# Housekeeping of the semaphore table and of the builder's signature: the Vector-engine ordering semaphores join the common name list

A Trainium2 kernel in raw Bass, reviewed for correctness before it was run.

## The reference

~~~python
import numpy as np
import jax
import jax.numpy as jnp
def _softmax(x, axis=-1):
    return jax.nn.softmax(x, axis=axis)
def _gelu(x):
    return jax.nn.gelu(x, approximate=True)
def _silu(x):
    return jax.nn.silu(x)
def _sigmoid(x):
    return jax.nn.sigmoid(x)
def _layernorm(x, axis=-1, eps=1e-05):
    m = jnp.mean(x, axis=axis, keepdims=True)
    v = jnp.var(x, axis=axis, keepdims=True)
    return (x - m) / jnp.sqrt(v + eps)
def _scatter_add(tgt, idx, src, axis=0):
    return tgt.at[idx].add(src)
def _segment_sum(src, seg, n):
    return jax.ops.segment_sum(src, seg, n)
kernel_name = 'mk_vit_tower_cls_d1_tok_img1024_r4_669928'
def setup_inputs(seed: int=0):
    np.random.seed(seed)
    _w = jnp.asarray
    def _rec_inputs():
        import jax
        import jax.numpy as jnp
        _rk = jax.random.key(seed)
        x = -0.000392918 + 0.999932 * jax.random.normal(jax.random.fold_in(_rk, 1), (32, 256, 256, 1), jnp.float32)
        cls_tok = 0.02 * jax.random.normal(jax.random.fold_in(_rk, 5), (1, 1, 256), jnp.float32)
        return (x, cls_tok)
    x, cls_tok = _rec_inputs()
    def _L0_tok_setup():
        import jax, jax.numpy as jnp
        import numpy as np
        INV_SQRT2 = 0.7071067811865476
        LEVEL = 3
        def _split(x, axis):
            ax = axis % x.ndim
            sl0 = [slice(None)] * x.ndim
            sl0[ax] = slice(0, None, 2)
            sl1 = [slice(None)] * x.ndim
            sl1[ax] = slice(1, None, 2)
            x0, x1 = (x[tuple(sl0)], x[tuple(sl1)])
            return ((x0 + x1) * INV_SQRT2, (x0 - x1) * INV_SQRT2)
        def _merge(lo, hi, axis):
            ax = axis % lo.ndim
            e = (lo + hi) * INV_SQRT2
            o = (lo - hi) * INV_SQRT2
            s = jnp.stack([e, o], axis=ax + 1)
            shape = list(lo.shape)
            shape[ax] *= 2
            return s.reshape(shape)
        def _dwt2(x):
            lo, hi = _split(x, -1)
            a, h = _split(lo, -2)
            v, d = _split(hi, -2)
            return (a, h, v, d)
        def _idwt2(a, h, v, d):
            lo = _merge(a, h, -2)
            hi = _merge(v, d, -2)
            return _merge(lo, hi, -1)
        key = jax.random.key(seed)
        ks = jax.random.split(key, 8)
        B, H, W = (16, 256, 256)
        x = jax.random.normal(ks[0], (B, H, W, 1), dtype=jnp.float32)
        na = H // 8 * (W // 8)
        n2 = H // 4 * (W // 4)
        n1 = H // 2 * (W // 2)
        scale = 0.02
        Wa = jax.random.normal(ks[1], (na, 1), dtype=jnp.float32) * scale
        ba = jnp.zeros((1,), jnp.float32)
        Wd1 = jax.random.normal(ks[2], (3 * na, 3), dtype=jnp.float32) * scale
        bd1 = jnp.zeros((3,), jnp.float32)
        Wd2 = jax.random.normal(ks[3], (3 * n2, 3), dtype=jnp.float32) * scale
        bd2 = jnp.zeros((3,), jnp.float32)
        Wd3 = jax.random.normal(ks[4], (3 * n1, 3), dtype=jnp.float32) * scale
        bd3 = jnp.zeros((3,), jnp.float32)
        return {'x': x, 'Wa': Wa, 'ba': ba, 'Wd1': Wd1, 'bd1': bd1, 'Wd2': Wd2, 'bd2': bd2, 'Wd3': Wd3, 'bd3': bd3}
    _L0_tok_all = _L0_tok_setup()
    _L0_tok_in = {k: v for k, v in _L0_tok_all.items() if k in ('Wa', 'ba', 'Wd1', 'bd1', 'Wd2', 'bd2', 'Wd3', 'bd3')}
    del _L0_tok_all
    def _L0_attn_setup():
        import jax, jax.numpy as jnp
        import numpy as np
        INF = 1000000000.0
        D = 256
        key = jax.random.key(seed)
        k_enc, k_r = jax.random.split(key)
        encoding = jax.random.normal(k_enc, (8, 512, D), dtype=jnp.float32)
        R = jax.random.normal(k_r, (D, D), dtype=jnp.float32) / D
        return {'encoding': encoding, 'R': R}
    _L0_attn_all = _L0_attn_setup()
    _L0_attn_in = {k: v for k, v in _L0_attn_all.items() if k in ('R',)}
    del _L0_attn_all
    def _L0_ffn_setup():
        import jax, jax.numpy as jnp
        import numpy as np
        EMBED_DIM = 256
        MLP_RATIO = 4
        NUM_EXPERTS = 8
        CAPACITY = 1.0
        LN_EPS = 1e-05
        def _layernorm(y, gamma, beta):
            mu = jnp.mean(y, axis=-1, keepdims=True)
            var = jnp.mean(jnp.square(y - mu), axis=-1, keepdims=True)
            return (y - mu) * jax.lax.rsqrt(var + LN_EPS) * gamma + beta
        key = jax.random.key(seed)
        k0, k1, k2, k3, k4, k5 = jax.random.split(key, 6)
        d = EMBED_DIM
        dd = EMBED_DIM * MLP_RATIO
        n = NUM_EXPERTS
        x = jax.random.normal(k0, (4, 512, d), dtype=jnp.float32)
        gate_w = jax.random.normal(k1, (n, d), dtype=jnp.float32) * 0.02
        ln_gamma = jnp.ones((d,), dtype=jnp.float32)
        ln_beta = jnp.zeros((d,), dtype=jnp.float32)
        fc1s = jax.random.normal(k2, (n, dd, d), dtype=jnp.float32) * (1.0 / np.sqrt(d))
        b1s = jax.random.normal(k3, (n, dd), dtype=jnp.float32) * 0.02
        fc2s = jax.random.normal(k4, (n, d, dd), dtype=jnp.float32) * (1.0 / np.sqrt(dd))
        b2s = jax.random.normal(k5, (n, d), dtype=jnp.float32) * 0.02
        return {'x': x, 'gate_w': gate_w, 'ln_gamma': ln_gamma, 'ln_beta': ln_beta, 'fc1s': fc1s, 'b1s': b1s, 'fc2s': fc2s, 'b2s': b2s}
    _L0_ffn_all = _L0_ffn_setup()
    _L0_ffn_in = {k: v for k, v in _L0_ffn_all.items() if k in ('gate_w', 'ln_gamma', 'ln_beta', 'fc1s', 'b1s', 'fc2s', 'b2s')}
    del _L0_ffn_all
    return {'x': x, 'cls_tok': cls_tok, 'L0_tok_Wa': _L0_tok_in['Wa'], 'L0_tok_ba': _L0_tok_in['ba'], 'L0_tok_Wd1': _L0_tok_in['Wd1'], 'L0_tok_bd1': _L0_tok_in['bd1'], 'L0_tok_Wd2': _L0_tok_in['Wd2'], 'L0_tok_bd2': _L0_tok_in['bd2'], 'L0_tok_Wd3': _L0_tok_in['Wd3'], 'L0_tok_bd3': _L0_tok_in['bd3'], 'L0_attn_R': _L0_attn_in['R'], 'L0_ffn_gate_w': _L0_ffn_in['gate_w'], 'L0_ffn_ln_gamma': _L0_ffn_in['ln_gamma'], 'L0_ffn_ln_beta': _L0_ffn_in['ln_beta'], 'L0_ffn_fc1s': _L0_ffn_in['fc1s'], 'L0_ffn_b1s': _L0_ffn_in['b1s'], 'L0_ffn_fc2s': _L0_ffn_in['fc2s'], 'L0_ffn_b2s': _L0_ffn_in['b2s']}
def reference(x, cls_tok, L0_tok_Wa, L0_tok_ba, L0_tok_Wd1, L0_tok_bd1, L0_tok_Wd2, L0_tok_bd2, L0_tok_Wd3, L0_tok_bd3, L0_attn_R, L0_ffn_gate_w, L0_ffn_ln_gamma, L0_ffn_ln_beta, L0_ffn_fc1s, L0_ffn_b1s, L0_ffn_fc2s, L0_ffn_b2s):
    import jax
    import jax.numpy as jnp
    def _L0_tok_ref(x, Wa, ba, Wd1, bd1, Wd2, bd2, Wd3, bd3):
        import jax, jax.numpy as jnp
        import numpy as np
        INV_SQRT2 = 0.7071067811865476
        LEVEL = 3
        def _split(x, axis):
            ax = axis % x.ndim
            sl0 = [slice(None)] * x.ndim
            sl0[ax] = slice(0, None, 2)
            sl1 = [slice(None)] * x.ndim
            sl1[ax] = slice(1, None, 2)
            x0, x1 = (x[tuple(sl0)], x[tuple(sl1)])
            return ((x0 + x1) * INV_SQRT2, (x0 - x1) * INV_SQRT2)
        def _merge(lo, hi, axis):
            ax = axis % lo.ndim
            e = (lo + hi) * INV_SQRT2
            o = (lo - hi) * INV_SQRT2
            s = jnp.stack([e, o], axis=ax + 1)
            shape = list(lo.shape)
            shape[ax] *= 2
            return s.reshape(shape)
        def _dwt2(x):
            lo, hi = _split(x, -1)
            a, h = _split(lo, -2)
            v, d = _split(hi, -2)
            return (a, h, v, d)
        def _idwt2(a, h, v, d):
            lo = _merge(a, h, -2)
            hi = _merge(v, d, -2)
            return _merge(lo, hi, -1)
        img = x[..., 0]
        B = img.shape[0]
        details = []
        cur = img
        for _ in range(LEVEL):
            cur, h, v, d = _dwt2(cur)
            details.append((h, v, d))
        aw = jax.nn.sigmoid(cur.reshape(B, -1) @ Wa + ba)
        rec = cur * aw[:, :, None]
        det_params = [(Wd1, bd1), (Wd2, bd2), (Wd3, bd3)]
        for (h, v, d), (Wd, bd) in zip(reversed(details), det_params):
            flat = jnp.stack([h, v, d], axis=1).reshape(B, -1)
            w = jax.nn.softmax(flat @ Wd + bd, axis=-1)
            rec = _idwt2(rec, h * w[:, 0, None, None], v * w[:, 1, None, None], d * w[:, 2, None, None])
        return rec
    def _L0_attn_ref(encoding, R):
        import jax, jax.numpy as jnp
        import numpy as np
        INF = 1000000000.0
        D = 256
        b, n, d = encoding.shape
        encR = jnp.einsum('bnd,de->bne', encoding, R)
        scores = jnp.einsum('bnd,bmd->bnm', encR, encoding)
        mask = jnp.where(jnp.tril(jnp.ones((n, n), dtype=bool)), 0.0, -INF).astype(scores.dtype)
        A = jax.nn.softmax(scores + mask, axis=2)
        return jnp.einsum('bnm,bmd->bnd', A, encoding)
    def _L0_ffn_ref(x, gate_w, ln_gamma, ln_beta, fc1s, b1s, fc2s, b2s):
        import jax, jax.numpy as jnp
        import numpy as np
        EMBED_DIM = 256
        MLP_RATIO = 4
        NUM_EXPERTS = 8
        CAPACITY = 1.0
        LN_EPS = 1e-05
        def _layernorm(y, gamma, beta):
            mu = jnp.mean(y, axis=-1, keepdims=True)
            var = jnp.mean(jnp.square(y - mu), axis=-1, keepdims=True)
            return (y - mu) * jax.lax.rsqrt(var + LN_EPS) * gamma + beta
        og_shape = x.shape
        d = og_shape[-1]
        xf = x.reshape(-1, d)
        bs = xf.shape[0]
        n = gate_w.shape[0]
        k = int(bs * CAPACITY) // n
        scores = xf @ gate_w.T
        scores = (jnp.tanh(scores) + 1.0) * 0.5
        vals, idx = jax.lax.top_k(scores.T, k)
        kept_w = vals.T
        flat_idx = idx.T.reshape(-1)
        y = xf[flat_idx].reshape(k, n, d)
        y = _layernorm(y, ln_gamma, ln_beta)
        h = jnp.einsum('knd,nfd->knf', y, fc1s) + b1s
        h = jax.nn.gelu(h, approximate=True)
        o = jnp.einsum('knf,ndf->knd', h, fc2s) + b2s
        o = o * kept_w[:, :, None]
        out = xf.at[flat_idx].add(o.reshape(k * n, d))
        return out.reshape(og_shape)
    h = _L0_tok_ref(x, L0_tok_Wa, L0_tok_ba, L0_tok_Wd1, L0_tok_bd1, L0_tok_Wd2, L0_tok_bd2, L0_tok_Wd3, L0_tok_bd3)
    h = jnp.concatenate([jnp.broadcast_to(cls_tok, (h.shape[0], 1, h.shape[2])), h], axis=1)
    h = h + _L0_attn_ref(_layernorm(h, axis=-1), L0_attn_R)
    h = h + _L0_ffn_ref(_layernorm(h, axis=-1), L0_ffn_gate_w, L0_ffn_ln_gamma, L0_ffn_ln_beta, L0_ffn_fc1s, L0_ffn_b1s, L0_ffn_fc2s, L0_ffn_b2s)
    return h
_drawn_inputs = setup_inputs
def setup_inputs(seed=0):
    import zlib
    import numpy as np
    out = dict(_drawn_inputs(seed))
    spreads = {'L0_tok_bd1': (0.0, 0.1),
     'L0_tok_bd2': (0.0, 0.1),
     'L0_tok_bd3': (0.0, 0.1),
     'L0_ffn_ln_gamma': (1.0, 0.2),
     'L0_ffn_ln_beta': (0.0, 0.1)}
    factors = {'L0_ffn_b1s': 8.0, 'L0_ffn_b2s': 6.067}
    for name, (base, spread) in spreads.items():
        noise = np.random.default_rng([zlib.crc32(name.encode()), seed]).standard_normal(out[name].shape)
        drawn = base * np.exp(spread * noise) if base else spread * noise
        out[name] = jnp.asarray(drawn.astype(out[name].dtype))
    for name, factor in factors.items():
        out[name] = (out[name] * factor).astype(out[name].dtype)
    return out
~~~

## The kernel before

This version passed the check below.

Parts that the change does not touch are left out, as marked.

~~~python
from contextlib import ExitStack
import concourse.bass as bass
from concourse import mybir
ALU = mybir.AluOpType
ACT = mybir.ActivationFunctionType
AX_X = mybir.AxisListType.X
F32 = mybir.dt.float32
F32R = mybir.dt.float32r
BF16 = mybir.dt.bfloat16
F16 = mybir.dt.float16
I32 = mybir.dt.int32
P = 128
NB = 32
NH = 2
D = 256
NT = 257
NE = 8
NF = 1024
KTOK = NB * NT // NE
NJ = 10
CG = 8
DG = D + NE
LEAF = 4
SLOTS = [P] * 8 + [KTOK - 8 * P]
CHUNKS = [(0, 3), (3, 6), (6, 9)]
TAIL_W = sum(SLOTS[6:])
EPS = 1e-5
MASKED = -1.0e9
PARTS = ((0, 0), (0, 1), (1, 0))
TESTS = 13
BITS = 26
CONST = {}
_at = 0
for _name, _n in [("ident", P), ("fwd", P), ("inv", P), ("same", P), ("before", P), ("causal", P),
                  ("sign", 3), ("slot", 9), ("batch", 1), ("diag", CG), ("pick", NJ), ("spread", 4 * P),
                  ("owner", 5), ("rep1", P), ("rep2", P), ("rep3", 2 * P)]:
    CONST[_name] = (_at, _at + _n)
    _at += _n
NCONST = _at
def build_program(nc, x, cls_tok, Wa, ba, Wd1, bd1, Wd2, bd2, Wd3, bd3, R, gate_w, gate_wT, gamma, beta,
                  fc1T, b1, fc2T, b2, b2T, const, out, debug=None):
    ctx = ExitStack()
    with ctx:
        def sb(name, shape, dt=F32):
            return ctx.enter_context(nc.sbuf_tensor(name, shape, dt))
        def sem(name):
            return ctx.enter_context(nc.semaphore(name))
        rows = nc.dram_tensor("rows", [NB * NT, DG], F32).ap()
        out_rows = out.rearrange("b t d -> (b t) d")
        bank = [ctx.enter_context(nc.psum_tensor(f"bank{i}", [P, 512], F32)) for i in range(8)]
        Zb, Hb, Tb, Rb, Sb, Pb, Ab0, Ab1 = bank
        Ab = [Ab0, Ab1]
        Lb = [bank[0], bank[1], bank[6]]
        RB = [{1: [bank[3 * h + k][:, 0:384] for k in range(3)], 3: [bank[3 * h + k][:, 384:480] for k in range(3)],
               2: [bank[6][:, 0:192], bank[6][:, 192:384], bank[7][:, 0:192]]} for h in range(NH)]
        RA = [bank[3 * h][:, 480:512] for h in range(NH)]
        C = sb("C", [P, NCONST])
        def cst(name):
            return C[:, CONST[name][0]:CONST[name][1]]
# ... lines 60 to 70 left out
        GL = sb("GL", [P, NB, NH, NE])
        GM = sb("GM", [P, NB, NH, NE])
        sd0 = sb("sd0", [P, NB, NH])
        dm = sb("dm", [P, NB, NH])
        GV = sb("GV", [P, NH, 2, 4, NB])
        V = sb("V", [P, 2, NT])
# ... lines 77 to 95 left out
        TB = sb("TB", [P, 2, NT + 3], BF16)
# ... lines 97 to 99 left out
        SM = sb("SM", [P, 9, 3])
# ... lines 101 to 115 left out
        def sb(name, shape, dt=F32):
            return phase.enter_context(nc.sbuf_tensor(name, shape, dt))
        BIG = sb("BIG", [P, NB * NH * D])
        XS = BIG[:, :].rearrange("p (h g b c) -> p h g b c", h=NH, b=NB, c=CG)
        ARENA = sb("ARENA", [P, 10816])
# ... lines 121 to 125 left out
        WP = cut(NH * D * NJ).rearrange("p (h c j) -> p h c j", h=NH, c=D)
# ... lines 127 to 136 left out
        Q = [cut(NH * D).rearrange("p (h c) -> p h c", h=NH) for _ in range(2)]
        Ex = [cut(NH * DG).rearrange("p (h c) -> p h c", h=NH) for _ in range(4)]
        ERT = [cut(2 * D).rearrange("p (c t) -> p c t", c=2) for _ in range(2)]
        PTS = [cut(384) for _ in range(2)]
        U = [cut(NH * DG).rearrange("p (h c) -> p h c", h=NH) for _ in range(2)]
# ... lines 142 to 147 left out
        ET = [sb(f"ET{i}", [P, 2, NT]) for i in range(2)]
# ... lines 149 to 151 left out
        ST = [sb(f"ST{i}", [P, 16]) for i in range(2)]
# ... lines 153 to 158 left out
        TUG = sb("TUG", [P, NB, NH, NE])
        TEG = sb("TEG", [P, NB, NH, NE])
        TST = sb("TST", [P, NB + 4, 16])
        LM = sb("LM", [CG * NJ, NB, CG])
# ... lines 163 to 168 left out
        CX = sb("CX", [P, DG])
# ... lines 170 to 173 left out
        cpw = sb("cpw", [P, 4])
        cgl = sb("cgl", [P, NE])
        phase.close()
        WH = [[ctx.enter_context(nc.sbuf_tensor(f"w{l}{'hl'[i]}{eh}", [P, k, n], F32R)) for i in range(2)]
              for l, k, n in ((1, 2, NF), (2, 8, D)) for eh in range(2)]
        w1s, w2s = WH[0:2], WH[2:4]
        hT = [[ctx.enter_context(nc.sbuf_tensor(f"h{'hl'[i]}{p}", [P, 8, 384], F32R)) for i in range(2)]
              for p in range(2)]
        yT = [None, None]
        yT[0] = ctx.enter_context(nc.sbuf_tensor("yh", [P, 2, 384], F32R))
        raw = ctx.enter_context(nc.sbuf_tensor("raw", [P, 2 * NF], F32))
        yT[1] = ctx.enter_context(nc.sbuf_tensor("yl", [P, 2, 384], F32R))
        yr = ctx.enter_context(nc.sbuf_tensor("yr", [P, 2, 384], F32))
        oT = ctx.enter_context(nc.sbuf_tensor("oT", [P, 2, TAIL_W], F32))
        hr = [ctx.enter_context(nc.sbuf_tensor(f"hr{i}", [P, 384], F32)) for i in range(2)]
        ob = [ctx.enter_context(nc.sbuf_tensor(f"ob{i}", [P, D], F32)) for i in range(3)]
        yg = [ctx.enter_context(nc.sbuf_tensor(f"yg{i}", [P, 9, DG], F32)) for i in range(2)]
        names = """ld_const ld_x0 ld_x1 ld_x2 ld_x3 ld_par ld_band0 ld_band1 ld_band2 ld_band3 ld_bias ld_cls cvt wp wp_part wp_v rep lg_mm lg_m lg_r z_mm z_c z_e bw_t bw_c w8_mm w8
            cls_d cls_p cls_a cls_t et0 cls_st cls_g zero
            xc xc_l z_done zw inv q h0 st0_b st0 var pow nrm hcE et et_ev er er_ev eg eg_ev sm nmax pexp pt pt_ev av u h1 rv
            st1_b st1 tug teg base yp tab base_st0 base_st1 yp_st0 yp_st1
            gt_c gt_t gt_v vt_st vsp_t vsp thr tc cn tk_c tk_mm
            ohd smm smc ixc ixd wld bld0 bld1 whi wlo hhi hlo yhi yr gat00 gat01 gat02 gat10 gat11 gat12 yt_t yt hmm hact om oadd omul omt oev obk scat0 scat1 scat2 idc""".split()
        s = {n: sem(n) for n in names}
        def after(eng, name, count):
            if not isinstance(count, int) or count > 0:
                eng.wait_ge(s[name], count)
        def apart(eng):
            eng.nop(nofuse=True)
        LAG = 4
        UNROLL = 4
        class Step:
            def __init__(self, i, k):
                self.n, self.p, self.r = i * UNROLL + k, k % 2, k % 4
                self.h = i * (UNROLL // 2) + k // 2
        HEAD, TAIL = 4, 28
        def steps(eng, emit):
            def images(i, k, bounded):
                return [Step(i, k)] + [Step(i, k + d) if not bounded or 0 <= k + d < NB else None
                                       for d in range(1, -LAG - 1, -1)]
            for k in range(HEAD):
# ... lines 215 to 258 left out
        def _(sp):
            sp.dma_start(C[:, :], const).then_inc(s["ld_const"], 16)
            for lv, W in ((1, Wd3), (3, Wd1), (2, Wd2)):
                rows_ = D >> lv
# ... lines 263 to 276 left out
            sp.dma_start(bet[:, :], beta).then_inc(s["ld_par"], 16)
            sp.dma_start(b1s[:, :, :], b1).then_inc(s["ld_par"], 16)
            sp.dma_start(b2c[:, :, :], b2T).then_inc(s["ld_par"], 16)
            after(sp, "cls_g", 1)
            cls_out = out.rearrange("b t d -> b (t d)")[:, 0:D]
            cls_rows = rows.rearrange("(b t) d -> b (t d)", b=NB)
            sp.dma_start(cls_out, cbs[0:NB, :]).then_inc(s["cls_st"], 16)
            sp.dma_start(cls_rows[:, 0:D], cyp[0:NB, :]).then_inc(s["cls_st"], 16)
            sp.dma_start(cls_rows[:, D:DG], vcls[0:NB, :]).then_inc(s["cls_st"], 16)
            out_img = out.rearrange("b t d -> b (t d)")
            rows_img = rows.rearrange("(b t) d -> b (t d)", b=NB)
# ... lines 288 to 296 left out
            def weights(el, eh, layer):
                q, e = el * 2 + eh, el + 4 * eh
                after(sp, "wlo", q * 2 + layer)
                if layer == 0:
                    sp.dma_start(raw[:, :], fc1T[bass.ds(e, 1), :, :].rearrange("e p c -> p (e c)"))\
                        .then_inc(s["wld"], 16)
                else:
                    sp.dma_start(raw[:, :], fc2T[bass.ds(e, 1), :, :].rearrange("e p c -> p (e c)"))\
                        .then_inc(s["wld"], 16)
                    after(sp, "oadd", (q - 1) * 6)
                    sp.dma_start(b2b[eh][:, :], b2[bass.ds(e, 1), :].partition_broadcast(P).rearrange("p e d -> p (e d)"))\
                        .then_inc(s[f"bld{eh}"], 16)
            sp.wait_ge(s["cls_g"], 1)
            weights(0, 0, 0)
            vt = rows_img[:, DG:].rearrange("b (h p e) -> p b h e", h=NH, p=P)[:, :, :, D:DG]
# ... lines 312 to 324 left out
        def _(po):
            g = nc.gpsimd
            g.memset(mhalf[:, :], -0.5).then_inc(s["zero"], 1)
            g.iota(iot[:, :], [[1, KTOK]], base=0, channel_multiplier=0, allow_small_or_imprecise_dtypes=True)\
                .then_inc(s["zero"], 1)
            po.wait_ge(s["cls_d"], 1)
            po.wait_ge(s["zero"], 1)
            g.tensor_tensor(cst8[:, 3:4], cst8[:, 2:3], mhalf[:, 0:1], ALU.pow).then_inc(s["cls_p"], 1)
            po.wait_ge(s["cls_d"], 2)
            g.tensor_tensor(cpw[:, 2:4], cpw[:, 0:2], mhalf[:, 0:2], ALU.pow).then_inc(s["cls_p"], 1)
            def columns(m):
                after(po, "xc", m.n)
# ... lines 337 to 362 left out
            def low(eh, q, layer):
                hi, lo = (w1s, w2s)[layer][eh]
                po.wait_ge(s["whi"], q * 2 + layer + 1)
                g.tensor_tensor(lo[:, :, :].rearrange("p a b -> p (a b)"), raw[:, :],
                                hi[:, :, :].rearrange("p a b -> p (a b)"), ALU.subtract).then_inc(s["wlo"], 1)
            low(0, 0, 0)
            low(0, 0, 1)
            tok = bass.IndirectOffsetOnAxis
            def gather(job):
                eh = job.eh
                for t, m in enumerate(SLOTS):
                    po.wait_ge(s["ixd"], job.q * 9 + t + 1)
                    apart(po)
                    g.indirect_dma_start(out=yg[eh][0:m, t, :], out_offset=None, in_=rows,
# ... lines 377 to 382 left out
                g.tensor_copy(sidx[eh][:, 0:8], idx[eh][:, 0:8])
                g.tensor_copy(sidx[eh][0:SLOTS[8], 8:9], idx[eh][0:SLOTS[8], 8:9]).then_inc(s["idc"], 1)
            def scatter(job):
                for t in range(job.t0, job.t1):
                    m = SLOTS[t]
                    po.wait_ge(s["omul"], job.q * 9 + t + 1)
                    if t == 0:
                        po.wait_ge(s["idc"], job.q + 1)
                        for r in range(3):
                            after(po, f"scat{r}", job.q * 48)
                    apart(po)
                    g.indirect_dma_start(out=out_rows, out_offset=tok(ap=sidx[job.eh][0:m, t:t + 1], axis=0),
                                         in_=ob[t % 3][0:m, :], in_offset=None, compute_op=ALU.add)\
                        .then_inc(s[f"scat{t % 3}"], 16)
            po.wait_ge(s["cls_st"], 48)
            for q in range(2):
                po.wait_ge(s[f"base_st{q}"], 16 * NB // 2)
# ... lines 400 to 411 left out
        def _(act):
# ... lines 413 to 417 left out
            A = nc.scalar
            for h in range(NH):
                for n, levels in enumerate(((1, 3), (2,))):
# ... lines 421 to 423 left out
                    last.then_inc(s["wp_v"], 1)
            act.wait_ge(s["cls_d"], 3)
            A.activation(cgl[:, :], cgl[:, :], ACT.Tanh).then_inc(s["cls_a"], 1)
            act.wait_ge(s["z_c"], 3)
            A.activation(z2[:, 1:NJ], z2[:, 1:NJ], ACT.Exp)
# ... lines 429 to 480 left out
            def high_rows(job):
                act.wait_ge(s["yr"], job.j + 1)
                after(act, "hmm", job.j * 8)
                A.activation(yT[0][:, :, 0:job.w], yr[:, :, 0:job.w], ACT.Copy).then_inc(s["yhi"], 1)
            act.wait_ge(s["gt_c"], 6)
            A.activation(GM[:, :, :, :], GL[:, :, :, :], ACT.Tanh).then_inc(s["gt_t"], 1)
            def emit(prev, cur, nxt, _tiles):
                if cur:
                    for f in range(8):
                        n = cur.j * 8 + f + 1
                        after(act, "hlo", n - 2)
                        act.wait_ge(s["hmm"], n)
                        apart(act)
                        A.activation(hr[f % 2][:, 0:cur.w], Lb[f % 3][:, 0:cur.w], ACT.Gelu_apprx_tanh,
                                     bias=b1s[:, bass.ds(cur.e, 1), f]).then_inc(s["hact"], 1)
                        act.wait_ge(s["hact"], n)
                        A.activation(hT[cur.p][0][:, f, 0:cur.w], hr[f % 2][:, 0:cur.w], ACT.Copy)\
                            .then_inc(s["hhi"], 1)
                if nxt:
                    high_rows(nxt)
                if cur and cur.q_next and cur.c != 1:
                    high(1 - cur.eh, cur.q + 1, cur.c // 2)
                if prev:
                    for t in range(prev.t0, prev.t1):
                        m = SLOTS[t]
                        if prev.c < 2:
                            act.wait_ge(s["oadd"], prev.q * 6 + t + 1)
                            src = ot[t % 2][0:m, :]
                        else:
                            act.wait_ge(s["obk"], prev.q + 1)
                            src = back_bank(t)[0:m, :]
                        after(act, f"scat{t % 3}", (prev.q * 3 + t // 3) * 16)
                        apart(act)
                        A.activation(ob[t % 3][0:m, :], src, ACT.Copy,
                                     scale=yg[prev.eh][0:m, t, bass.ds(prev.e + D, 1)]).then_inc(s["omul"], 1)
            act.wait_ge(s["xc"], NB)
            high(0, 0, 0)
# ... lines 518 to 522 left out
        def _(pe):
            T = nc.tensor
# ... lines 525 to 557 left out
            last.then_inc(s["lg_mm"], 1)
            pe.wait_ge(s["cls_t"], 1)
            for c in range(2):
                last = T.transpose(Tb[:, c * P:(c + 1) * P], CX[:, c * P:(c + 1) * P], ident)
            last.then_inc(s["et0"], 1)
            pe.wait_ge(s["lg_r"], 1)
            T.matmul(Hb[0:NB, 0:NJ], lgr[:, :], cst("pick")[0:CG * NJ, :], start=True, stop=True).then_inc(s["z_mm"], 1)
# ... lines 565 to 646 left out
            def place(job, t):
                n, m = job.q * 9 + t, SLOTS[t]
                if t == 0:
                    pe.wait_ge(s["ohd"], job.q + 1)
                after(pe, "smc", n - 1 if isinstance(job.q, int) and job.q == 0 else n)
                T.matmul(place_bank(job, t)[0:m, 0:NT + 3], oh[:, t * P:t * P + m], TB[:, job.eh, :], start=True,
                         stop=True).then_inc(s["smm"], 1)
            def turn(job):
                after(pe, "yt", job.j)
                pe.wait_ge(s[f"gat{job.eh}{job.c}"], 48 * (job.el + 1))
                for d in range(2):
                    for t in range(job.t0, job.t1):
                        m, at = SLOTS[t], (t - job.t0) * P
                        last = T.transpose(bank[2 + d][:, at:at + m], yg[job.eh][0:m, t, d * P:(d + 1) * P],
                                           ident[0:m, 0:m])
                last.then_inc(s["yt_t"], 1)
            def emit(prev, cur, nxt, tiles):
                if cur:
                    if cur.c == 0:
                        pe.wait_ge(s["wlo"], cur.q * 2 + 1)
                    pe.wait_ge(s["yt"], cur.j + 1)
                    for f in range(8):
                        after(pe, "hact", cur.j * 8 + max(0, f - 2))
                        if f == 2 and isinstance(cur.j, int) and cur.j == 0:
                            pe.wait_ge(s["smc"], 9)
                        for n, (d, i, k) in enumerate((d, i, k) for d in range(2) for i, k in PARTS):
                            last = T.matmul(Lb[f % 3][:, 0:cur.w], w1s[cur.eh][i][:, d, f * P:(f + 1) * P],
                                            yT[k][:, d, 0:cur.w], start=(n == 0), stop=(n == 5))
                        last.then_inc(s["hmm"], 1)
                        for tile in spread(early(prev, tiles), f, 8):
                            place(*tile)
                if nxt:
                    turn(nxt)
                if prev:
                    if prev.c == 0:
                        pe.wait_ge(s["wlo"], prev.q * 2 + 2)
                    pe.wait_ge(s["hlo"], (prev.j + 1) * 8)
                    for t in range(prev.t0, prev.t1) if prev.c < 2 else ():
                        at = (t - prev.t0) * P
# ... lines 686 to 688 left out
                        for n, (f, i, k) in enumerate((f, i, k) for f in range(8) for i, k in PARTS):
                            last = T.matmul(bank[4 + t % 2][:, 0:D], hT[prev.p][i][:, f, at:at + P],
                                            w2s[prev.eh][k][:, f, :], start=(n == 0), stop=(n == 23))
                        last.then_inc(s["om"], 1)
                        for tile in spread(tiles[-3:], t - prev.t0, 3):
                            place(*tile)
                    if prev.c == 2:
                        for d in range(2):
                            after(pe, "oadd", prev.q * 6 + 5 + d)
                            for n, (f, i, k) in enumerate((f, i, k) for f in range(8) for i, k in PARTS):
                                last = T.matmul(bank[4 + d][:, 0:TAIL_W], w2s[prev.eh][i][:, f, d * P:(d + 1) * P],
                                                hT[prev.p][k][:, f, 0:TAIL_W], start=(n == 0), stop=(n == 23))
                            last.then_inc(s["omt"], 1)
                            for tile in spread(tiles, d, 2):
                                place(*tile)
                        pe.wait_ge(s["oev"], prev.q * 2 + 2)
                        for d in range(2):
                            for t in range(prev.t0, prev.t1):
                                m, at = SLOTS[t], (t - prev.t0) * P
                                last = T.transpose(back_bank(t)[0:m, d * P:(d + 1) * P], oT[:, d, at:at + m], ident)
                        last.then_inc(s["obk"], 1)
            pe.wait_ge(s["tc"], 1)
            for t in range(9):
# ... lines 712 to 716 left out
        def _(dve):
# ... lines 718 to 733 left out
                    for u in range(1 << (lv - 1)):
                        last = v.scalar_tensor_tensor(out=dst[:, :, q, u, :], in0=B[0].rearrange("p (x j) -> p x j", j=3),
                                                      scalar=sign, in1=bs.rearrange("p (x j) -> p x j", j=3),
                                                      op0=ALU.mult, op1=op)
                return last
            for h in range(NH):
                dve.wait_ge(s["wp_v"], 2 * h + 1)
                weights_as_image(1, h)
                weights_as_image(3, h)
                v.tensor_copy(WP[:, h, :, 0:1].rearrange("p (x u) j -> p x (u j)", u=8),
                              RA[h].unsqueeze(2).to_broadcast([P, 32, 8]))
                dve.wait_ge(s["wp_v"], 2 * h + 2)
                last = weights_as_image(2, h)
                last.then_inc(s["wp"], 1)
            dve.wait_ge(s["ld_cls"], 32)
            k = [0]
            def link(ins):
                k[0] += 1
                ins.then_inc(s["cls_t2"], 1)
                dve.wait_ge(s["cls_t2"], k[0])
            s["cls_t2"] = sem("cls_chain")
            link(v.bn_stats(cbn[:, :], clsb[:, :]))
            link(v.bn_aggr(cst8[:, 0:2], cbn[:, :]))
            v.tensor_scalar(cst8[:, 2:3], cst8[:, 1:2], EPS, None, ALU.add).then_inc(s["cls_d"], 1)
            v.tensor_reduce(sg[:, :], gwb[:, :, :], AX_X, ALU.add)
            dve.wait_ge(s["cls_p"], 1)
            link(v.tensor_scalar(CX[:, 0:D], clsb[:, :], cst8[:, 0:1], cst8[:, 3:4], ALU.subtract, ALU.mult))
            for e in range(NE):
                last = v.tensor_tensor_reduce(out=junk[:, :], in0=CX[:, 0:D], in1=gwb[:, e, :], scale=1.0, scalar=0.0,
                                              op0=ALU.mult, op1=ALU.add, accum_out=CX[:, D + e:D + e + 1])
                last = link(last)
            link(v.tensor_tensor(ch[:, 0:D], clsb[:, :], CX[:, 0:D], ALU.add))
            v.tensor_copy(junk[:, 0:1], CX[:, 0:1]).then_inc(s["cls_t"], 1)
            link(v.bn_stats(cbn[:, :], ch[:, 0:D]))
            for e in range(NE):
                link(v.tensor_tensor_reduce(out=junk[:, :], in0=ch[:, 0:D], in1=gwb[:, e, :], scale=1.0, scalar=0.0,
                                            op0=ALU.mult, op1=ALU.add, accum_out=ch[:, D + e:D + e + 1]))
            link(v.bn_aggr(cst8[:, 4:6], cbn[:, :]))
            v.tensor_scalar(cpw[:, 0:1], cst8[:, 5:6], EPS, None, ALU.add)
            v.tensor_scalar(cpw[:, 1:2], cst8[:, 5:6], 1.0 + EPS, EPS * EPS, ALU.mult, ALU.add).then_inc(s["cls_d"], 1)
            dve.wait_ge(s["cls_p"], 2)
            link(v.tensor_scalar(cyp[:, :], ch[:, 0:D], cst8[:, 4:5], cpw[:, 2:3], ALU.subtract, ALU.mult))
            v.tensor_tensor(cbs[:, :], cyp[:, :], ch[:, 0:D], ALU.add)
# ... lines 777 to 779 left out
            v.tensor_scalar(cyp[:, :], ch[:, 0:D], cst8[:, 4:5], cpw[:, 3:4], ALU.subtract, ALU.mult)\
                .then_inc(s["cls_d"], 1)
            dve.wait_ge(s["cls_a"], 1)
            v.tensor_scalar(vcls[:, :], cgl[:, :], 1.0, 0.5, ALU.add, ALU.mult).then_inc(s["cls_g"], 1)
            dve.wait_ge(s["cls_g"], 1)
            v.memset(one[:, :], 1.0)
            v.memset(Tv[:, :], 0.0)
# ... lines 787 to 796 left out
            v.tensor_reduce(lgr[:, :], LM[:, :, :], AX_X, ALU.add).then_inc(s["lg_r"], 1)
            dve.wait_ge(s["et0"], 1)
            for q in range(2):
                last = v.tensor_copy(ET[q][:, :, 0], Tb[:, 0:D].rearrange("p (c t) -> p c t", c=2)[:, :, 0])
# ... lines 801 to 928 left out
            sh = [P, NB, NH, NE]
            def col(a, b, step=1, late=LAG):
                return TST[:, late:late + NB, a:b:step]
            def wide(ap):
# ... lines 933 to 942 left out
            v.tensor_tensor(TEG[:, :, :, :], TEG[:, :, :, :], wide(sd0[:, :, :]), ALU.mult).then_inc(s["gt_c"], 1)
            dve.wait_ge(s["gt_c"], 3)
            v.tensor_tensor(GL[:, :, :, :], GL[:, :, :, :], TEG[:, :, :, :], ALU.add).then_inc(s["gt_c"], 1)
            dve.wait_ge(s["gt_c"], 4)
            v.tensor_tensor(GL[:, :, :, :], GL[:, :, :, :], GM[:, :, :, :], ALU.add).then_inc(s["gt_c"], 1)
            dve.wait_ge(s["gt_c"], 5)
            v.tensor_tensor(GL[:, :, :, :], GL[:, :, :, :], wide(col(10, 12)), ALU.mult).then_inc(s["gt_c"], 1)
            dve.wait_ge(s["gt_t"], 1)
            for h in range(NH):
                last = v.tensor_scalar(GV[:, h, :, :, :].rearrange("p a e b -> p (a e) b"),
                                       GM[:, :, h, :].rearrange("p b e -> p e b"), 1.0, 0.5, ALU.add, ALU.mult)
            last.then_inc(s["vsp_t"], 1)
            for h in range(NH):
                v.tensor_scalar(GL[:, :, h, :], GM[:, :, h, :], 1.0, 0.5, ALU.add, ALU.mult).then_inc(s["gt_v"], 1)
            dve.wait_ge(s["vsp"], 1)
            last = v.tensor_copy(V[:, :, 1:NT].rearrange("p a (h t) -> p a h t", h=NH),
                                 bank[0][:, :].rearrange("p (h a t) -> p a h t", h=NH, a=2))
            link(last)
            s["step"] = sem("search_step")
            def test(n):
                for eh in range(2):
                    last = v.tensor_scalar(ge[:, eh, :], V[:, eh, :], Tc[:, eh:eh + 1], None, ALU.is_ge, ALU.add,
                                           accum_out=cnt[:, eh:eh + 1])
                last.then_inc(s["cn"], 1)
                dve.wait_ge(s["step"], n * 6)
                v.scalar_tensor_tensor(out=Tn[:, :], in0=bit[:, :], scalar=0.5, in1=Tv[:, :], op0=ALU.mult, op1=ALU.add)\
                    .then_inc(s["step"], 1)
                dve.wait_ge(s["thr"], n + 1)
                v.scalar_tensor_tensor(out=mm2[:, :], in0=bank[1][:, 0:2], scalar=KTOK - 0.5, in1=bit[:, :],
                                       op0=ALU.is_ge, op1=ALU.mult).then_inc(s["step"], 1)
                v.scalar_tensor_tensor(out=Tp[:, :], in0=bank[1][:, 0:2], scalar=KTOK - 0.5, in1=Tc[:, :],
                                       op0=ALU.is_ge, op1=ALU.mult).then_inc(s["step"], 1)
                dve.wait_ge(s["step"], n * 6 + 3)
                v.tensor_tensor(Tc[:, :], Tn[:, :], mm2[:, :], ALU.add).then_inc(s["step"], 1)
                v.tensor_scalar(bit[:, :], bit[:, :], 0.5, None, ALU.mult).then_inc(s["step"], 1)
                v.tensor_tensor(Tv[:, :], Tv[:, :], Tp[:, :], ALU.max).then_inc(s["step"], 1)
                dve.wait_ge(s["step"], n * 6 + 4)
            with dve.Fori(0, BITS // TESTS) as i:
                for u in range(TESTS):
                    test(i * TESTS + u)
            dve.wait_ge(s["step"], BITS * 6)
            for eh in range(2):
                v.tensor_scalar(ge[:, eh, :], V[:, eh, :], Tv[:, eh:eh + 1], None, ALU.is_gt, ALU.add,
                                accum_out=cgt[:, eh:eh + 1])
                last = v.tensor_scalar(eq[:, eh, :], V[:, eh, :], Tv[:, eh:eh + 1], None, ALU.is_equal, ALU.add,
                                       accum_out=tot[:, eh:eh + 1])
            last.then_inc(s["tk_c"], 1)
            dve.wait_ge(s["tk_c"], 1)
            for eh in range(2):
                last = v.tensor_tensor_scan(sc[:, eh, :], one[:, :], eq[:, eh, :], 0.0, ALU.mult, ALU.add)
            dve.wait_ge(s["tk_mm"], 1)
            v.tensor_scalar(need[:, :], bank[2][:, 0:2], -1.0, float(KTOK), ALU.mult, ALU.add)
            link(v.tensor_copy(mm2[:, :], bank[3][:, 0:2]))
            link(v.tensor_tensor(need[:, :], need[:, :], mm2[:, :], ALU.subtract))
            for eh in range(2):
                last = v.scalar_tensor_tensor(out=eq[:, eh, :], in0=sc[:, eh, :], scalar=need[:, eh:eh + 1],
                                              in1=eq[:, eh, :], op0=ALU.is_le, op1=ALU.mult)
            link(last)
            link(v.tensor_tensor(ge[:, :, :], ge[:, :, :], eq[:, :, :], ALU.add))
            for eh in range(2):
                last = v.tensor_tensor_scan(sc[:, eh, :], one[:, :], ge[:, eh, :], 0.0, ALU.mult, ALU.add)
            link(last)
            v.tensor_copy(tot[:, :], sc[:, :, NT - 1]).then_inc(s["tk_c"], 1)
            v.tensor_tensor(TB[:, :, 0:NT], sc[:, :, :], ge[:, :, :], ALU.subtract)
            v.tensor_copy(TB[:, :, NT:NT + 1], cst("batch").unsqueeze(1).to_broadcast([P, 2, 1]))
            dve.wait_ge(s["tk_mm"], 2)
            link(v.tensor_scalar(beg[:, :], bank[4][:, 0:2], 1.0, None, ALU.mult))
            v.tensor_tensor(fin[:, :], beg[:, :], tot[:, :], ALU.add)
            link(v.tensor_copy(TB[:, :, NT + 1], beg[:, :]))
            link(v.tensor_copy(mm2[:, :], TB[:, :, NT + 1]))
            link(v.tensor_tensor(TB[:, :, NT + 2], beg[:, :], mm2[:, :], ALU.subtract))
            for e in range(2):
                last = v.tensor_tensor((begM, finM)[e][:, :, :], (beg, fin)[e][:, :].unsqueeze(1).to_broadcast([P, 5, 2]),
                                       cst("owner").unsqueeze(2).to_broadcast([P, 5, 2]), ALU.mult)
            last.then_inc(s["tc"], 1)
            dve.wait_ge(s["tc"], 1)
            s["ohu"] = sem("slots_begun")
            s["row"] = sem("row_chain")
            def one_hot(job):
                after(dve, "smm", job.q * 9)
                v.tensor_scalar(ohu[:, :], iot[:, :], begM[:, bass.ds(job.el, 1), job.eh], None, ALU.is_ge)\
                    .then_inc(s["ohu"], 1)
                dve.wait_ge(s["ohu"], job.q + 1)
                v.scalar_tensor_tensor(out=oh[:, :], in0=iot[:, :], scalar=finM[:, bass.ds(job.el, 1), job.eh],
                                       in1=ohu[:, :], op0=ALU.is_lt, op1=ALU.mult).then_inc(s["ohd"], 1)
            def place(job, t):
                m, n = SLOTS[t], job.q * 9 + t
                if t == 0:
                    if not isinstance(job.q, int) or job.q > 1:
                        for c in range(3):
                            dve.wait_ge(s[f"gat{job.eh}{c}"], 48 * job.el)
                        dve.wait_ge(s["idc"], job.q - 1)
                r0 = n * 3
                B = place_bank(job, t)
                dve.wait_ge(s["smm"], n + 1)
                v.tensor_copy(SM[0:m, t, :], B[0:m, NT:NT + 3]).then_inc(s["row"], 1)
                dve.wait_ge(s["row"], r0 + 1)
                v.scalar_tensor_tensor(out=rk[0:m, t:t + 1], in0=cst("slot")[0:m, t:t + 1], scalar=SM[0:m, t, 1:2],
                                       in1=SM[0:m, t, 2:3], op0=ALU.subtract, op1=ALU.subtract)\
                    .then_inc(s["row"], 1)
                dve.wait_ge(s["row"], r0 + 2)
                v.tensor_scalar(jk[0:m, :], B[0:m, 0:NT], rk[0:m, t:t + 1], None, ALU.is_le, ALU.add,
                                accum_out=pos[0:m, t:t + 1]).then_inc(s["smc"], 1)
                v.tensor_scalar(rowf[0:m, t:t + 1], SM[0:m, t, 0:1], float(NT), -1.0, ALU.mult, ALU.add)\
                    .then_inc(s["row"], 1)
                dve.wait_ge(s["smc"], n + 1)
                dve.wait_ge(s["row"], r0 + 3)
                v.tensor_tensor(idx[job.eh][0:m, t:t + 1], rowf[0:m, t:t + 1], pos[0:m, t:t + 1], ALU.add)\
                    .then_inc(s["ixd"], 1)
                if t == 8 and job.q_next:
                    one_hot(Job(job.el, job.eh * 3 + 3))
            def scaled(job):
                dve.wait_ge(s["yt_t"], job.j + 1)
                for d in range(2):
                    last = v.tensor_scalar(yr[:, d, 0:job.w], bank[2 + d][:, 0:job.w], gam[:, d:d + 1],
                                           bet[:, d:d + 1], ALU.mult, ALU.add)
                last.then_inc(s["yr"], 1)
            def low_rows(job):
                dve.wait_ge(s["yhi"], job.j + 1)
                v.tensor_tensor(yT[1][:, :, 0:job.w], yr[:, :, 0:job.w], yT[0][:, :, 0:job.w], ALU.subtract)\
                    .then_inc(s["yt"], 1)
            def emit(prev, cur, nxt, tiles):
                if cur:
                    for f in range(8):
                        n = cur.j * 8 + f + 1
                        dve.wait_ge(s["hhi"], n)
                        v.tensor_tensor(hT[cur.p][1][:, f, 0:cur.w], hr[f % 2][:, 0:cur.w],
                                        hT[cur.p][0][:, f, 0:cur.w], ALU.subtract).then_inc(s["hlo"], 1)
                        for tile in spread(early(prev, tiles), f, 8):
                            place(*tile)
# ... lines 1073 to 1076 left out
                if prev:
                    if prev.c == 0:
                        dve.wait_ge(s[f"bld{prev.eh}"], (prev.el + 1) * 16)
                    for t in range(prev.t0, prev.t1) if prev.c < 2 else ():
                        m = SLOTS[t]
                        dve.wait_ge(s["om"], prev.q * 6 + t + 1)
                        if t < 2:
                            after(dve, "omul", prev.q * 9)
                        else:
                            dve.wait_ge(s["omul"], prev.q * 9 + t - 1)
                        v.tensor_tensor(ot[t % 2][0:m, :], bank[4 + t % 2][0:m, 0:D], b2b[prev.eh][0:m, :], ALU.add)\
                            .then_inc(s["oadd"], 1)
                        for tile in spread(tiles[-3:], t - prev.t0, 3):
                            place(*tile)
                        if nxt and t == prev.t0:
                            low_rows(nxt)
                    if prev.c == 2:
                        for d in range(2):
                            dve.wait_ge(s["omt"], prev.q * 2 + d + 1)
                            if d == 0:
                                after(dve, "obk", prev.q)
                            apart(dve)
                            v.tensor_scalar(oT[:, d, :], bank[4 + d][:, 0:TAIL_W], b2c[:, bass.ds(prev.e, 1), d], None,
                                            ALU.add).then_inc(s["oev"], 1)
                            if nxt and d == 1:
                                low_rows(nxt)
                            for tile in spread(tiles, d, 2):
                                place(*tile)
            dve.wait_ge(s["ld_par"], 96)
            dve.wait_ge(s["zero"], 2)
            one_hot(Job(0, 0))
            for t in range(9):
# ... lines 1109 to 1167 left out
def kernel(x, cls_tok, L0_tok_Wa, L0_tok_ba, L0_tok_Wd1, L0_tok_bd1, L0_tok_Wd2, L0_tok_bd2, L0_tok_Wd3, L0_tok_bd3,
# ... lines 1169 to 1195 left out
    args = [nc.dram_tensor(f"in_{k}", a.shape, mybir.dt.from_np(a.dtype), kind="ExternalInput").ap()
            for k, a in arrays.items()]
    out = nc.dram_tensor("out_0", (NB, NT, D), F32, kind="ExternalOutput").ap()
# ... lines 1199 to 1202 left out
~~~

## The change

The change puts all semaphores in one place. The four that the Vector-engine code made for itself (the link chain, the threshold search, the one-hot start and the row chain) join the `names` list and are used under those names. The semaphore `ixc` and the parameter `debug` are dropped because nothing needs them. The instruction streams, wait values and memory layout are meant to stay as they were.

~~~diff
--- before.py
+++ after.py
@@ -37,9 +37,9 @@
     CONST[_name] = (_at, _at + _n)
     _at += _n
 NCONST = _at
 def build_program(nc, x, cls_tok, Wa, ba, Wd1, bd1, Wd2, bd2, Wd3, bd3, R, gate_w, gate_wT, gamma, beta,
-                  fc1T, b1, fc2T, b2, b2T, const, out, debug=None):
+                  fc1T, b1, fc2T, b2, b2T, const, out):
     ctx = ExitStack()
     with ctx:
         def sb(name, shape, dt=F32):
             return ctx.enter_context(nc.sbuf_tensor(name, shape, dt))
@@ -188,13 +188,13 @@
         hr = [ctx.enter_context(nc.sbuf_tensor(f"hr{i}", [P, 384], F32)) for i in range(2)]
         ob = [ctx.enter_context(nc.sbuf_tensor(f"ob{i}", [P, D], F32)) for i in range(3)]
         yg = [ctx.enter_context(nc.sbuf_tensor(f"yg{i}", [P, 9, DG], F32)) for i in range(2)]
         names = """ld_const ld_x0 ld_x1 ld_x2 ld_x3 ld_par ld_band0 ld_band1 ld_band2 ld_band3 ld_bias ld_cls cvt wp wp_part wp_v rep lg_mm lg_m lg_r z_mm z_c z_e bw_t bw_c w8_mm w8
-            cls_d cls_p cls_a cls_t et0 cls_st cls_g zero
+            chain search_step slots_begun row_chain cls_d cls_p cls_a cls_t et0 cls_st cls_g zero
             xc xc_l z_done zw inv q h0 st0_b st0 var pow nrm hcE et et_ev er er_ev eg eg_ev sm nmax pexp pt pt_ev av u h1 rv
             st1_b st1 tug teg base yp tab base_st0 base_st1 yp_st0 yp_st1
             gt_c gt_t gt_v vt_st vsp_t vsp thr tc cn tk_c tk_mm
-            ohd smm smc ixc ixd wld bld0 bld1 whi wlo hhi hlo yhi yr gat00 gat01 gat02 gat10 gat11 gat12 yt_t yt hmm hact om oadd omul omt oev obk scat0 scat1 scat2 idc""".split()
+            ohd smm smc ixd wld bld0 bld1 whi wlo hhi hlo yhi yr gat00 gat01 gat02 gat10 gat11 gat12 yt_t yt hmm hact om oadd omul omt oev obk scat0 scat1 scat2 idc""".split()
         s = {n: sem(n) for n in names}
         def after(eng, name, count):
             if not isinstance(count, int) or count > 0:
                 eng.wait_ge(s[name], count)
@@ -748,11 +748,10 @@
             dve.wait_ge(s["ld_cls"], 32)
             k = [0]
             def link(ins):
                 k[0] += 1
-                ins.then_inc(s["cls_t2"], 1)
-                dve.wait_ge(s["cls_t2"], k[0])
-            s["cls_t2"] = sem("cls_chain")
+                ins.then_inc(s["chain"], 1)
+                dve.wait_ge(s["chain"], k[0])
             link(v.bn_stats(cbn[:, :], clsb[:, :]))
             link(v.bn_aggr(cst8[:, 0:2], cbn[:, :]))
             v.tensor_scalar(cst8[:, 2:3], cst8[:, 1:2], EPS, None, ALU.add).then_inc(s["cls_d"], 1)
             v.tensor_reduce(sg[:, :], gwb[:, :, :], AX_X, ALU.add)
@@ -957,31 +956,30 @@
             dve.wait_ge(s["vsp"], 1)
             last = v.tensor_copy(V[:, :, 1:NT].rearrange("p a (h t) -> p a h t", h=NH),
                                  bank[0][:, :].rearrange("p (h a t) -> p a h t", h=NH, a=2))
             link(last)
-            s["step"] = sem("search_step")
             def test(n):
                 for eh in range(2):
                     last = v.tensor_scalar(ge[:, eh, :], V[:, eh, :], Tc[:, eh:eh + 1], None, ALU.is_ge, ALU.add,
                                            accum_out=cnt[:, eh:eh + 1])
                 last.then_inc(s["cn"], 1)
-                dve.wait_ge(s["step"], n * 6)
+                dve.wait_ge(s["search_step"], n * 6)
                 v.scalar_tensor_tensor(out=Tn[:, :], in0=bit[:, :], scalar=0.5, in1=Tv[:, :], op0=ALU.mult, op1=ALU.add)\
-                    .then_inc(s["step"], 1)
+                    .then_inc(s["search_step"], 1)
                 dve.wait_ge(s["thr"], n + 1)
                 v.scalar_tensor_tensor(out=mm2[:, :], in0=bank[1][:, 0:2], scalar=KTOK - 0.5, in1=bit[:, :],
-                                       op0=ALU.is_ge, op1=ALU.mult).then_inc(s["step"], 1)
+                                       op0=ALU.is_ge, op1=ALU.mult).then_inc(s["search_step"], 1)
                 v.scalar_tensor_tensor(out=Tp[:, :], in0=bank[1][:, 0:2], scalar=KTOK - 0.5, in1=Tc[:, :],
-                                       op0=ALU.is_ge, op1=ALU.mult).then_inc(s["step"], 1)
-                dve.wait_ge(s["step"], n * 6 + 3)
-                v.tensor_tensor(Tc[:, :], Tn[:, :], mm2[:, :], ALU.add).then_inc(s["step"], 1)
-                v.tensor_scalar(bit[:, :], bit[:, :], 0.5, None, ALU.mult).then_inc(s["step"], 1)
-                v.tensor_tensor(Tv[:, :], Tv[:, :], Tp[:, :], ALU.max).then_inc(s["step"], 1)
-                dve.wait_ge(s["step"], n * 6 + 4)
+                                       op0=ALU.is_ge, op1=ALU.mult).then_inc(s["search_step"], 1)
+                dve.wait_ge(s["search_step"], n * 6 + 3)
+                v.tensor_tensor(Tc[:, :], Tn[:, :], mm2[:, :], ALU.add).then_inc(s["search_step"], 1)
+                v.tensor_scalar(bit[:, :], bit[:, :], 0.5, None, ALU.mult).then_inc(s["search_step"], 1)
+                v.tensor_tensor(Tv[:, :], Tv[:, :], Tp[:, :], ALU.max).then_inc(s["search_step"], 1)
+                dve.wait_ge(s["search_step"], n * 6 + 4)
             with dve.Fori(0, BITS // TESTS) as i:
                 for u in range(TESTS):
                     test(i * TESTS + u)
-            dve.wait_ge(s["step"], BITS * 6)
+            dve.wait_ge(s["search_step"], BITS * 6)
             for eh in range(2):
                 v.tensor_scalar(ge[:, eh, :], V[:, eh, :], Tv[:, eh:eh + 1], None, ALU.is_gt, ALU.add,
                                 accum_out=cgt[:, eh:eh + 1])
                 last = v.tensor_scalar(eq[:, eh, :], V[:, eh, :], Tv[:, eh:eh + 1], None, ALU.is_equal, ALU.add,
@@ -1015,15 +1013,13 @@
                 last = v.tensor_tensor((begM, finM)[e][:, :, :], (beg, fin)[e][:, :].unsqueeze(1).to_broadcast([P, 5, 2]),
                                        cst("owner").unsqueeze(2).to_broadcast([P, 5, 2]), ALU.mult)
             last.then_inc(s["tc"], 1)
             dve.wait_ge(s["tc"], 1)
-            s["ohu"] = sem("slots_begun")
-            s["row"] = sem("row_chain")
             def one_hot(job):
                 after(dve, "smm", job.q * 9)
                 v.tensor_scalar(ohu[:, :], iot[:, :], begM[:, bass.ds(job.el, 1), job.eh], None, ALU.is_ge)\
-                    .then_inc(s["ohu"], 1)
-                dve.wait_ge(s["ohu"], job.q + 1)
+                    .then_inc(s["slots_begun"], 1)
+                dve.wait_ge(s["slots_begun"], job.q + 1)
                 v.scalar_tensor_tensor(out=oh[:, :], in0=iot[:, :], scalar=finM[:, bass.ds(job.el, 1), job.eh],
                                        in1=ohu[:, :], op0=ALU.is_lt, op1=ALU.mult).then_inc(s["ohd"], 1)
             def place(job, t):
                 m, n = SLOTS[t], job.q * 9 + t
@@ -1034,20 +1030,20 @@
                         dve.wait_ge(s["idc"], job.q - 1)
                 r0 = n * 3
                 B = place_bank(job, t)
                 dve.wait_ge(s["smm"], n + 1)
-                v.tensor_copy(SM[0:m, t, :], B[0:m, NT:NT + 3]).then_inc(s["row"], 1)
-                dve.wait_ge(s["row"], r0 + 1)
+                v.tensor_copy(SM[0:m, t, :], B[0:m, NT:NT + 3]).then_inc(s["row_chain"], 1)
+                dve.wait_ge(s["row_chain"], r0 + 1)
                 v.scalar_tensor_tensor(out=rk[0:m, t:t + 1], in0=cst("slot")[0:m, t:t + 1], scalar=SM[0:m, t, 1:2],
                                        in1=SM[0:m, t, 2:3], op0=ALU.subtract, op1=ALU.subtract)\
-                    .then_inc(s["row"], 1)
-                dve.wait_ge(s["row"], r0 + 2)
+                    .then_inc(s["row_chain"], 1)
+                dve.wait_ge(s["row_chain"], r0 + 2)
                 v.tensor_scalar(jk[0:m, :], B[0:m, 0:NT], rk[0:m, t:t + 1], None, ALU.is_le, ALU.add,
                                 accum_out=pos[0:m, t:t + 1]).then_inc(s["smc"], 1)
                 v.tensor_scalar(rowf[0:m, t:t + 1], SM[0:m, t, 0:1], float(NT), -1.0, ALU.mult, ALU.add)\
-                    .then_inc(s["row"], 1)
+                    .then_inc(s["row_chain"], 1)
                 dve.wait_ge(s["smc"], n + 1)
-                dve.wait_ge(s["row"], r0 + 3)
+                dve.wait_ge(s["row_chain"], r0 + 3)
                 v.tensor_tensor(idx[job.eh][0:m, t:t + 1], rowf[0:m, t:t + 1], pos[0:m, t:t + 1], ALU.add)\
                     .then_inc(s["ixd"], 1)
                 if t == 8 and job.q_next:
                     one_hot(Job(job.el, job.eh * 3 + 3))
~~~

## The check

The check is the build for the chip, then a run in the instruction-level simulator with its race detector on. The run must end, and the outputs must be finite and agree with the reference within bounds. The ways it can end:

A. it passes
B. a data race: two accesses to the same memory (SBUF, PSUM or DRAM) that nothing orders, a PSUM bank conflict among them
C. a semaphore race: a wait that different increments can meet, or an increment or clear that is not ordered with a wait and can change what the wait sees
D. deadlock or hang: instructions wait on each other for ever, whether the build finds the cycle, the simulator stops, or the run times out
E. NaN or inf turns up in an output or on the way
F. wrong values: finite, but they differ from the reference by more than the check allows
G. a read of memory that was never written or still holds another tile's data, or an access out of bounds
H. the build refuses the kernel: no space, an operand or instruction that the hardware rules do not allow, or a check of the builder such as low-precision accumulation
I. the chip stops the program with an error

## The review, before the run

The version before this one passed, and the diff touches no operand, shape, engine or wait count. What can break is therefore a name that no longer resolves, two chains that now share one semaphore, or a changed allocation.

**Name resolution (least trust).** Four dictionary keys are renamed: `cls_t2`, `step`, `ohu` and `row`. A remaining use would raise KeyError at build.
- In the parts shown, every use is renamed: both in `link`, all in `test`, `s["search_step"], BITS * 6` after the loop, both in `one_hot`, and all six in `place`.
- The old keys were assigned inside the `dve` function. That function stands after the `sp`, `po`, `act` and `pe` functions, so those probably never used them. Left-out users could sit only in later `dve` lines.
- `ixc` leaves the list. The index path shown goes through `ixd`: `place` increments it, and `gather` waits `job.q * 9 + t + 1`. No shown line or f-string key (`gat..`, `scat..`, `bld..`, `base_st..`) forms `ixc`.
- `debug` was a trailing default argument. No shown line reads it, and the left-out call site is unchanged. These left-out lines are the only real exposure.

**Sharing.** `chain`, `search_step`, `slots_begun` and `row_chain` each appear once in `names`, and none existed there before. `s = {n: sem(n) for n in names}` therefore makes four distinct semaphores, with no two old counters merged. The tensors `ohu` and `one` are Python variables and not keys of `s`, so renaming the keys does not touch them.

**Allocation.** The old semaphores were entered on `ctx` through `sem`, and so are the new ones, so their lifetime lasts to the end of the program. `phase.close()` frees only what was entered on `phase`, which the shown code uses for SBUF tensors. The list now has about 122 names. The old total was one higher, counting the four late ones and `ixc`. The Trainium skill's overview gives 256 semaphores per core, and some of those are reserved. Only the numbering moves.

**Counts, worked out again.**
- `chain`: `k[0]` rises by one per `link`, and the wait for `k[0]` follows at once. Increment and wait were renamed together.
- `search_step`: each `test` has six increments: `Tn`, `mm2`, `Tp`, `Tc`, `bit` and `Tv`.
  - The first wait in `test` is for `n * 6`, after the compares and before `Tn`, so the earlier test is complete when `Tn` is formed.
  - The wait for `n * 6 + 3` covers `Tn`, `mm2` and `Tp` before `Tc` and `Tv` are rewritten.
  - The wait for `n * 6 + 4` covers `Tc` before the next compare.
  - With `TESTS` 13 and two trips, n ends at 25. The total is 156, which equals `BITS * 6`.
- `slots_begun`: one per `one_hot` call, waited as `job.q + 1`. Nine calls end at 9.
- `row_chain`: three per slot tile (`SM`, `rk`, `rowf`), with `r0 = n * 3` and waits at +1, +2 and +3. There are 8 × 9 tiles, so it ends at 216. The `jk` compare increments `smc`, which is waited separately before `idx` is formed.

**Same-engine read after write.** The skill's Vector engine page warns that the drain between operations does not make this safe. The waits that guard it are all still there: `SM` to `rk`, `rk` to the compare, and `rowf` and `pos` to `idx`.

**Everything else is untouched.**
- PSUM banks: `place_bank`, `Lb`, and banks 2 to 5 keep their `smc`, `hact`, `yt` and `oadd` guards.
- DMA: `gat`, `scat`, `bld` and `wld` keep their multiples of 16.
- Reused buffers `ob`, `ot`, `hr`, `oT` and `yg` keep their waits.
- No new read, no new tile, no changed dtype and no changed arithmetic, so no path to uninitialised reads, NaN or drift.

Chances: A 95%, B 0.5%, C 0.5%, D 0.5%, E 0.2%, F 0.5%, G 0.3%, H 2.3%, I 0.2%.

Forecast: A.

## The result

The version passed the check.

## Which parts matter

Each of these was run through the same check:

- the change without its part at lines 752 to 961 (from `ins.then_inc(s["cls_t2"], 1)`) of the kernel before: was refused by the build ("AssertionError: semaphore name "search_step" already allocated /   line 1197, in kernel: build_program(nc, *args, out) /   line 716, in build_program: @block.vector")

## Why

The change moves four semaphores from late `sem(...)` calls in the Vector-engine code into `names` and renames the keys under which they are found. It passed because each move is complete: the name is registered once, the old registration is gone, and every use that the build reaches carries the new key.

**One registration per name.** This is the riskiest place, and a run decides it.
- `s = {n: sem(n) for n in names}` runs before the engine functions and now registers `search_step`. `sem` enters `nc.semaphore(name)` on `ctx`, which stays open to the end, so the name is still taken when the Vector function is traced.
- The version before had `s["step"] = sem("search_step")` there.
- With the part at lines 752 to 961 left out, that line stays beside the new list. The build stopped inside `@block.vector` with `semaphore name "search_step" already allocated`.
- The removal of that line is therefore required. `s["ohu"] = sem("slots_begun")` and `s["row"] = sem("row_chain")` have the same form and would be expected to fail in the same way (not run).
- `s["cls_t2"] = sem("cls_chain")` differs. Its registered name was `cls_chain`, and the list now holds `chain`. The left-out-part run kept it with its old uses, and the build went past it to the `search_step` line, so it did not collide.

**Every use follows the key.** `link` increments and waits on `s["chain"]`. `test` and the wait after the loop use `search_step`, `one_hot` uses `slots_begun`, and `place` uses `row_chain`. A forgotten `s["row"]` would be a missing dictionary key at build (not run). The pass shows that none was left in code the build traces, the left-out lines included.

**The removed names.** `ixc` and `debug` are gone and the build finished, so nothing it traced needed them. The index path shown uses `ixd`: `place` increments it and `gather` waits for `job.q * 9 + t + 1`.

**Counts are the old ones.**
- `link` raises `k[0]` with each increment and waits for that value.
- `test` makes six increments. There are 26 tests, which gives 156, the value of `BITS * 6`.
- `slots_begun` gets one increment per `one_hot` call, and the wait is for `job.q + 1`.
- `row_chain` gets three per slot tile, with waits at `r0 + 1`, `r0 + 2` and `r0 + 3`.

Had two of the chains been given one shared name, these absolute counts could have been met by the wrong increments (not run). The four names are distinct and were not in the list before.

**Allocation.** The list holds 122 names. The version before had 119 in the list and the four late ones, 123 among those shown. The new version thus needs one semaphore fewer.

The evidence does not show separately that dropping `ixc`, dropping `debug` or renaming the other three was needed. Only one part was run left out, and that part holds both the `link` rename and the removal of the `search_step` registration. Its message names only the latter.

## On a chip

The change leaves the instructions and wait values shown as they were but can alter which hardware semaphore each name receives; whether any such number is kept for the runtime on a chip is not settled by a simulator pass, and this rests on nothing shown. The 122 of the list fit in the 256 semaphores per core that the Trainium skill's architecture page gives, of which some are reserved.

## The review in hindsight

The forecast was right. What decided it was checking each renamed key against its uses, finding the four names distinct, and working out the counts of `search_step` and `row_chain` as unchanged.

There is one gap. The review listed what can break as "a name that no longer resolves, two chains that now share one semaphore, or a changed allocation". A name registered twice is missing. "each appear once in `names`, and none existed there before" checks the list only; it does not compare the list with the `sem(...)` calls that stood later in the function. The left-out-part run shows that this is a build refusal. The diff closes the point by deleting `sem("search_step")`, `sem("slots_begun")` and `sem("row_chain")`, and a line saying so belonged in the review. The build failure that the review spelled out was an unresolved name, which is a different route to the same letter.

## What to carry to other kernels

When a resource made late is moved into a common table, check two things: every use has the new key, and the old creation call is gone. The string passed to the allocator counts, not only the dictionary key: here `sem("search_step")` under the key `step` collided with the list entry as soon as both were present. Then confirm that the moved names are distinct and that each counter keeps its own increments and absolute waits.
